# A change to a kernel

A Trainium2 kernel in raw Bass. Each change is traced through the code before it is run; then its result is given, and at the end why.

## The inputs

The reference program's inputs, by name, type and shape:

~~~text
L0_attn_hidden_states: float32 [8, 256, 128]
L0_attn_in_proj_w: float32 [512, 128]
L0_attn_conv_w: float32 [256, 32, 4]
L0_attn_conv_b: float32 [256]
L0_attn_ln_g: float32 [256]
L0_attn_ln_b: float32 [256]
L0_attn_fc_w: float32 [128, 256]
L0_attn_fc_b: float32 [128]
L0_attn_cproj_w: float32 [256, 128]
L0_attn_cproj_b: float32 [256]
L0_attn_out_w: float32 [128, 256]
L0_ffn_gate_w: float32 [8, 128]
L0_ffn_w1: float32 [8, 128, 352]
L0_ffn_w2: float32 [8, 352, 128]
L0_ffn_w3: float32 [8, 128, 352]
L1_attn_Wqkv: float32 [128, 384]
L1_attn_bqkv: float32 [384]
L1_attn_Wout: float32 [128, 128]
L1_attn_bout: float32 [128]
L1_attn_omega: float32 [8, 32]
L1_ffn_w1_w: float32 [512, 128]
L1_ffn_w1_s: float32 [512]
L1_ffn_w2_w: float32 [512, 128]
L1_ffn_w2_s: float32 [512]
L1_ffn_h1_w: float32 [512, 512]
L1_ffn_h1_s: float32 [512]
L1_ffn_h2_w: float32 [512, 512]
L1_ffn_h2_s: float32 [512]
L1_ffn_w3_w: float32 [128, 512]
L1_ffn_w3_s: float32 [128]
~~~

## The kernel

This version passes the check below. Parts that the changes do not touch are left out, as marked.

~~~python
import numpy as np
import concourse.bass as bass
from concourse import mybir
from contextlib import ExitStack
P = 128
BATCHES, SEQ, D = 8, 256, 128
TOKENS = BATCHES * SEQ
TILES = SEQ // P
INNER, TAPS, GROUPS = 256, 4, 8
PAD = TAPS - 1
GROUP_WIDTH = INNER // GROUPS
EXPERTS, TOP_K, HIDDEN = 8, 2, 352
HIDDEN_TILES = -(-HIDDEN // P)
SLOT_TILES = TOKENS * TOP_K // P + EXPERTS - 1
DUMMY_TILES = EXPERTS - 1
FULL_AFTER = ((4, 9), (6, 6))
AHEAD = sum(n for _, n in FULL_AFTER)
PHASE_ENDS = [b for b, _ in FULL_AFTER] + [TOKENS // 256]
PHASE_TILES = [n for _, n in FULL_AFTER] + [SLOT_TILES - AHEAD]
PHASE_FIRST = [sum(PHASE_TILES[:k]) for k in range(len(PHASE_TILES))]
PHASES = len(PHASE_TILES)
STEP_K = TILES * TOP_K
WIDE = D + 2
AT_SCORE, AT_DEST = D, D + 1
ANSWERS = TOKENS * TOP_K + (EXPERTS + DUMMY_TILES) * P
RING = 11
EARLY_BATCHES = 4
FIRST_TILES = TOKENS // BATCHES * EARLY_BATCHES * TOP_K // P + EXPERTS - 1 - FULL_AFTER[0][1]
FIRST_END = AHEAD + FIRST_TILES
REGION = TOKENS + P
ROWS = EXPERTS * REGION + DUMMY_TILES * P
HEADS, FEATS = 16, 32
HEAD_DIM = D // HEADS
GROUP_HEADS = P // FEATS
HEAD_GROUPS = HEADS // GROUP_HEADS
FF = 512
FF_TILES = FF // P
# ... lines 38 to 43 stand in the diff
AT_COUNT = AT_RANK + TILES * EXPERTS
TABLE_STEPS = 16
SPLIT_AT = (15, 17, 19, 21, 27, 29, 31, 33)
EXPERTS_AT = {0: (0, 1), 1: (2, 3), 2: (4, 5), 3: (6,), 4: (7,)}
LOW_FIRST = {2: 2, 3: 4, 4: 6, 5: 7}
LOW_LAST = {1: (0, 1), 2: (3,), 3: (5,)}
C_IDENT, C_BEFORE, C_KVMASK = 0, P, 2 * P
C_IOTA = C_KVMASK + 2 * FEATS
C_BASE = C_IOTA + EXPERTS
C_UPTO = C_BASE + EXPERTS
C_TILE = C_UPTO + EXPERTS * EXPERTS
C_ROW = C_TILE + SLOT_TILES
MEMSETS = 5
C_TINY = C_ROW + SLOT_TILES
C_DEST = C_TINY + 1
C_SPLIT = C_DEST + BATCHES * TILES * TOP_K
C_ALL = C_SPLIT + 3
# ... lines 61 to 74 left out
def wait(engine, semaphore, value):
    if not isinstance(value, int) or value > 0:
        engine.wait_ge(semaphore, value)
def build(nc, A, out):
    fp32, f32r, bf16 = mybir.dt.float32, mybir.dt.float32r, mybir.dt.bfloat16
    u32, i32 = mybir.dt.uint32, mybir.dt.int32
    ALU, ACT, AX = mybir.AluOpType, mybir.ActivationFunctionType, mybir.AxisListType
    ctx = ExitStack()
    with ctx:
        def sb(name, shape, dt=fp32):
            return ctx.enter_context(nc.sbuf_tensor("sb_" + name, shape, dt))
# ... lines 86 to 91 left out
        got_first = sb("got_first", [P, EARLY_BATCHES, TILES, TOP_K, D])
        w_h, fc_wT, cproj, out_wT, fc_g, cproj_bb, w_gate, conv_b = (got_first[:, n // TILES, n % TILES, :, :] for n in range(8))
        w_gate, conv_b = (w.rearrange("p k d -> p (k d)") for w in (w_gate, conv_b))
        rows_of = sb("rows_of", [P, BATCHES, TILES * TOP_K, WIDE])
        rows_by_k = rows_of[:, :, :, :].rearrange("p b (t k) c -> p b t k c", k=TOP_K)
# ... lines 97 to 119 left out
        before = sb("before", [P, P], bf16)
# ... lines 121 to 148 left out
        mid = sb("mid", [P, SEQ])
        res = sb("res", [P, TILES * D])
        x1T = sb("x1T", [P, SEQ])
        stats = sb("stats", [P, TILES, 6])
        mv = sb("mv", [P, TILES, 2])
        veps = sb("veps", [P, TILES])
        minus_half_var, step_of = sb("minus_half_var", [P, TILES]), sb("step_of", [P, TILES])
        rstd = sb("rstd", [P, TILES])
        stats_odd = sb("stats_odd", [P, TILES, 6])
        mv_odd = sb("mv_odd", [P, TILES, 2])
        rstd_odd = sb("rstd_odd", [P, TILES])
        res_of, stats_of, mv_of, rstd_of = (res, work[:, 2, SEQ:]), (stats, stats_odd), (mv, mv_odd), (rstd, rstd_odd)
        stats_h = sb("stats_h", [P, TILES, 6])
        mv_h = sb("mv_h", [P, TILES, 2])
        veps_h = sb("veps_h", [P, TILES])
        rstd_hs = sb("rstd_hs", [P, 2, TILES])
# ... lines 165 to 172 stand in the diff
        either = sb("either", [P, TILES, EXPERTS], bf16)
        earlier = sb("earlier", [P, TILES, EXPERTS], bf16)
        rank_of = sb("rank_of", [P, TILES * TOP_K, EXPERTS])
        row = sb("row", [P, BATCHES, TILES * TOP_K], u32)
        n_tiles_i = sb("n_tiles_i", [P, EXPERTS], i32)
        n_tiles = sb("n_tiles", [P, EXPERTS], i32)
        avail = sb("avail", [P, EXPERTS])
        upto_p = sb("upto_p", [P, EXPERTS, EXPERTS])
        upto = sb("upto", [P, 1 + EXPERTS])
        share = sb("share", [P, EXPERTS])
        taken = sb("taken", [P, 2 * EXPERTS + 1])
        need_i = sb("need_i", [P, EXPERTS], i32)
        need = sb("need", [P, EXPERTS], i32)
        first_share = sb("first_share", [P, EXPERTS])
        upto_2 = sb("upto_2", [P, 1 + 2 * EXPERTS])
        region_2 = sb("region_2", [P, 2 * EXPERTS])
# ... lines 189 to 213 left out
        got_last = w2[:, :, :, :].rearrange("p e h d -> p (e h d)").rearrange("p (n t k d) -> p n t k d", t=TILES, k=TOP_K, d=D)
        def got(b):
            return got_first[:, b, :, :, :] if b < EARLY_BATCHES else got_last[:, b - EARLY_BATCHES, :, :, :]
        x_kept = rows_by_k[:, :, :, 0, 0:D]
# ... lines 218 to 260 left out
        g0 = sems("g0", "x_hi x_lo front gate h mv rstd pre tr pre_tr hT fc mid out res"
                  " mv1 rstd1 x1 kept x1_tr x1T logits choice below exps weigh score"
                  " rank_mm added place row carry sent_0 sent_1 sent_2")
# ... lines 264 to 279 left out
        def _(sp):
# ... lines 281 to 317 left out
            for phase in range(PHASES - 1):
                sp.wait_ge(tb["ready"], phase + 1)
                batches = PHASE_ENDS[phase] - (PHASE_ENDS[phase - 1] if phase else 0)
                sp.wait_ge(sent_of[phase], 16 * TILES * TOP_K * batches)
# ... lines 322 to 331 left out
            sp.wait_ge(sent_of[PHASES - 1], 16 * TILES * TOP_K * (BATCHES - PHASE_ENDS[-2]))
            sp.wait_ge(wt["zero_rows"], 16 * (EXPERTS + 1))
            by_token = answers[0:TOKENS * TOP_K, :].rearrange("(b t p k) d -> b p t (k d)", t=TILES, p=P, k=TOP_K)
# ... lines 335 to 365 left out
        def _(pool):
# ... lines 367 to 384 left out
            def scatter(b, some):
                phase = sum(b >= end for end in PHASE_ENDS)
                for r in some:
                    nc.gpsimd.indirect_dma_start(
                        routed[:, :], bass.IndirectOffsetOnAxis(ap=row[:, b, r:r + 1], axis=0),
# ... lines 390 to 397 left out
            def scatter_some(b, some):
                if live(b, BATCHES):
                    pool.wait_ge(g0["kept"], b + 1)
                    pool.wait_ge(g0["score"], b + 1)
# ... lines 402 to 435 left out
            def scaled_out():
                nc.gpsimd.tensor_tensor(ff_out_w[:, :, :], ff_out[:, :, :],
                                        ff_out_s[:, :].unsqueeze(1).to_broadcast([P, FF_TILES, D]), ALU.mult).then_inc(wt["ff_out"], 1)
# ... lines 439 to 463 left out
            def store_answers(t):
# ... lines 465 to 467 left out
                nc.gpsimd.indirect_dma_start(
                    answers[:, :], bass.IndirectOffsetOnAxis(ap=routed_row(t)[:, AT_DEST:AT_DEST + 1].bitcast(u32), axis=0),
# ... lines 470 to 550 left out
        def _(act):
# ... lines 552 to 569 left out
                wait(act, g0["h"], b)
                nc.scalar.activation(gate[:, :, :], front_ps[b % 2][:, :, INNER:], ACT.Silu).then_inc(g0["gate"], 1)
            high_part(0)
            for t in range(2):
                front_high(t)
            high_part(1)
            def x1_of(b):
                act.wait_ge(g0["x1_tr"], b + 1)
                wait(act, g0["logits"], b)
                nc.scalar.activation(x1T[:, :], ps[:, ROUTE_BANK[b], 0:SEQ], ACT.Copy).then_inc(g0["x1T"], 1)
                act.wait_ge(g0["x1"], b + 1)
                nc.scalar.activation(rows_by_k[:, b, :, 1, 0:D], rows_by_k[:, b, :, 0, 0:D], ACT.Copy).then_inc(g0["kept"], 1)
            def mid_of(b):
                act.wait_ge(g0["pre_tr"], b + 1)
                act.wait_ge(wt["small"], 2)
                wait(act, g0["out"], b)
                nc.scalar.activation(mid[:, :], ps[:, 5, SEQ:], ACT.Silu, bias=fc_bias[:, 0:1]).then_inc(g0["mid"], 1)
# ... lines 587 to 594 stand in the diff
                nc.scalar.activation(hT[:, b % 2, :, :].rearrange("p t f -> p (t f)"), ps[:, 4, :], ACT.Copy).then_inc(g0["hT"], 1)
            def conv_step(i):
                if live(i + 1, BATCHES) and i > 0:
                    high_part(i + 1)
                if live(i - 1, BATCHES):
                    hidden_rows(i - 1)
                if live(i - 3, BATCHES):
                    exps_of(i - 3)
                    nc.scalar.activation(touched[:, :], ones[:, 0:1], ACT.Silu)
                if live(i - 1, BATCHES):
                    mid_of(i - 1)
                gate_of(i)
                if live(i - 2, BATCHES):
                    x1_of(i - 2)
                for e in EXPERTS_AT.get(i, ()):
                    act.wait_ge(ld["w13_a"] if e < EXPERTS // 2 else ld["w13_b"], 16)
                    nc.scalar.activation(w13_hi[:, e, :], w13[:, e, :], ACT.Copy).then_inc(wt["moe_hi"], 1)
            for i in range(BATCHES):
                conv_step(i)
            def high_row(t):
                if live(t, SLOT_TILES):
                    act.wait_ge(mo["tr"], t + 1)
                    wait(act, mo["up"], t - FLY + 1)
                    nc.scalar.activation(rT_hi[:, t % FLY, :], ps[:, 0, 0:P], ACT.Copy).then_inc(mo["hi"], 1)
            def gate_row(u):
                if live(u, SLOT_TILES):
                    act.wait_ge(mo["up"], u + 1)
                    wait(act, mo["hid"], u - FLY + 1)
                    nc.scalar.activation(act1[:, u % FLY, :], ps[:, 2, 0:HIDDEN], ACT.Silu,
                                         scale=routed_row(u)[:, AT_SCORE:AT_SCORE + 1]).then_inc(mo["act1"], 1)
            def answer(u):
                if live(u, SLOT_TILES):
                    act.wait_ge(mo["down"], u + 1)
                    nc.scalar.activation(routed_row(u)[:, 0:D], ps[:, 5, 0:D], ACT.Copy).then_inc(mo["out"], 1)
            hidden_rows(7)
            high_row(0)
# ... lines 631 to 649 stand in the diff
                high_row(t)
                gate_row(t - 1)
                answer(t - 4)
                if t in SPLIT_AT:
                    r = SPLIT_AT.index(t)
                    act.wait_ge(ld["ff_h0"] if r < FF_TILES else ld["ff_h1"], 16)
                    nc.scalar.activation(fh_hi[:, r, :], ff_h[r // FF_TILES][:, r % FF_TILES, :], ACT.Copy).then_inc(wt["ff_hi"], 1)
            for t in range(6, 39):
                expert_step(t)
            def biased_and_squared(b, part):
                if live(b, BATCHES):
                    act.wait_ge(at["qk"], 2 * b + part + 1)
                    wait(act, at["qf"] if part else at["kf"], b)
                    w = 1 - part
                    if b == 0:
                        act.wait_ge(wt["ff_lo"], FF_TILES)
                    nc.scalar.activation(st[:, 2 * part, :], qk_ps(b, part), ACT.Identity, bias=qk_b[:, w:w + 1])
                    nc.scalar.activation(st[:, 2 * part + 1, :], qk_ps(b, part), ACT.Square, bias=qk_b[:, w:w + 1]).then_inc(at["st"], 1)
            def key_exps(b):
                if live(b, BATCHES):
                    act.wait_ge(at["kf"], b + 1)
                    wait(act, at["kv_mm"], b)
                    nc.scalar.activation(kp[:, :, :, :].rearrange("p g t f -> p g (t f)"), features, ACT.Exp).then_inc(at["kp"], 1)
            def query_exps(b):
                if live(b, BATCHES):
                    act.wait_ge(at["qf"], b + 1)
                    wait(act, at["nd"], b)
                    nc.scalar.activation(qp[:, :, :], features, ACT.Exp).then_inc(at["qp"], 1)
# ... lines 678 to 773 left out
        def _(dve):
# ... lines 775 to 800 left out
            def normalise_rows(b, src, mv_, rstd_, sem):
                for t in range(TILES):
                    last = V.scalar_tensor_tensor(x_kept[:, b, t, :], src[:, t * D:(t + 1) * D], mv_[:, t, 0:1],
                                                  rstd_[:, t:t + 1].to_broadcast([P, D]), ALU.subtract, ALU.mult)
# ... lines 805 to 826 left out
            for t in range(2):
                V.tensor_copy(cproj_bb[:, t, :], cproj_b[:, t:t + 1].to_broadcast([P, P])).then_inc(wt["cproj_bb"], 1)
                V.tensor_scalar(fc_g[:, t, :], fc_wT[:, t, :], ln_gb[:, t:t + 1], None, ALU.mult).then_inc(wt["fc_g"], 1)
            dve.wait_ge(ld["const"], 16)
            V.tensor_copy(before[:, :], const[:, C_BEFORE:C_BEFORE + P]).then_inc(wt["before"], 1)
            V.tensor_scalar(base_row[:, :, :], const[:, C_BASE:C_BASE + EXPERTS].unsqueeze(1).to_broadcast([P, TILES, EXPERTS]),
                            ident[:, 0:1], None, ALU.mult).then_inc(wt["before"], 1)
            V.tensor_copy(first_rows[:, :], const[:, C_ROW:C_ROW + max(PHASE_TILES)]).then_inc(wt["before"], 1)
            V.tensor_copy(tiny3[:, :], const[:, C_TINY:C_TINY + 1].to_broadcast([P, 2])).then_inc(at["tiny3"], 1)
# ... lines 836 to 857 left out
            def small_weights():
                dve.wait_ge(wt["small_mm"], 4)
                V.scalar_tensor_tensor(fc_g[:, :, :], ps[:, 2, 0:D].unsqueeze(1).to_broadcast([P, 2, D]), -1.0 / INNER, fc_g[:, :, :],
                                       ALU.mult, ALU.add).then_inc(wt["fc_g"], 1)
                V.tensor_copy(mid_out[:, :], ps[:, 4, 0:D]).then_inc(wt["small"], 1)
                V.tensor_tensor(fc_bias[:, :], ps[:, 6, 0:1], fc_b[:, :], ALU.add).then_inc(wt["small"], 1)
                split3(out_b3[:, :], ps[:, 5, 0:D], out_bias, b_part[:, 0:D], b_rest[:, 0:D], wt["out_b3"])
            iota = const[:, C_IOTA:C_IOTA + EXPERTS]
            base = const[:, C_BASE:C_BASE + EXPERTS]
            logits = [ps[:, n, SEQ:SEQ + TILES * EXPERTS].rearrange("p (t e) -> p t e", e=EXPERTS) for n in ROUTE_BANK]
            rank_ps = [ps[:, n, AT_RANK:AT_RANK + TILES * EXPERTS].rearrange("p (t e) -> p t e", e=EXPERTS) for n in ROUTE_BANK]
            def best(b):
                dve.wait_ge(g0["logits"], b + 1)
                alone(dve, carrier["dve"])
                for t in range(TILES):
                    last = V.max(top[:, t, :], logits[b][:, t, :])
                last.then_inc(g0["choice"], 1)
            def best_at(b):
                dve.wait_ge(g0["choice"], 4 * b + 1)
                alone(dve, carrier["dve"])
# ... lines 878 to 885 stand in the diff
                dve.wait_ge(g0["choice"], 4 * b + 2)
                V.tensor_tensor(by_choice, iota.unsqueeze(1).unsqueeze(1).to_broadcast([P, TILES, TOP_K, EXPERTS]),
                                top_at[:, :, 0:TOP_K].unsqueeze(3).to_broadcast([P, TILES, TOP_K, EXPERTS]),
                                ALU.is_equal).then_inc(g0["choice"], 1)
            def mark_both(b):
                dve.wait_ge(g0["choice"], 4 * b + 3)
                wait(dve, g0["rank_mm"], b)
                V.tensor_tensor(either[:, :, :], by_choice[:, :, 0, :], by_choice[:, :, 1, :], ALU.add).then_inc(g0["choice"], 1)
            def add_first(b):
                dve.wait_ge(g0["choice"], 4 * b + 4)
                wait(dve, g0["carry"], b)
                V.tensor_tensor(earlier[:, 1, :], earlier[:, 0, :], either[:, 0, :], ALU.add).then_inc(g0["added"], 1)
            count_ps = [ps[:, n, AT_COUNT:AT_COUNT + EXPERTS] for n in ROUTE_BANK]
            def read_counts(b):
                phase = PHASE_ENDS.index(b + 1)
                if phase == 0:
                    dve.wait_ge(wt["before"], 10)
                    V.tensor_scalar(need_i[:, :], count_ps[b], float(P - 1), None, ALU.add).then_inc(tb["rest"], 1)
                else:
                    dve.wait_ge(tb["step"], TABLE_STEPS * phase)
                if b == BATCHES - 1:
                    V.tensor_tensor(ends[:, :], count_ps[b], base, ALU.add).then_inc(tb["ends"], 1)
                V.tensor_scalar(n_tiles_i[:, :], count_ps[b], float(P - 1) if b == BATCHES - 1 else 0.0, None, ALU.add).then_inc(tb["step"], 1)
            tri = const[:, C_UPTO:C_UPTO + EXPERTS * EXPERTS].rearrange("p (a b) -> p a b", b=EXPERTS)
            def share_tiles(phase):
                at = TABLE_STEPS * phase
                dve.wait_ge(tb["step"], at + 1)
                V.tensor_scalar(n_tiles[:, :], n_tiles_i[:, :], P.bit_length() - 1, None, ALU.logical_shift_right).then_inc(tb["step"], 1)
                dve.wait_ge(tb["step"], at + 2)
                V.tensor_tensor(avail[:, :], n_tiles[:, :], taken[:, 0:EXPERTS], ALU.subtract).then_inc(tb["step"], 1)
                dve.wait_ge(tb["step"], at + 3)
                V.tensor_tensor(upto_p[:, :, :], tri, avail[:, :].unsqueeze(1).to_broadcast([P, EXPERTS, EXPERTS]), ALU.mult).then_inc(tb["step"], 1)
                dve.wait_ge(tb["step"], at + 4)
                V.reduce_sum(upto[:, 1:], upto_p[:, :, :], axis=AX.X).then_inc(tb["step"], 1)
                dve.wait_ge(tb["step"], at + 5)
                V.tensor_scalar(upto[:, 1:], upto[:, 1:], float(PHASE_TILES[phase]), None, ALU.min).then_inc(tb["step"], 1)
                dve.wait_ge(tb["step"], at + 6)
                V.tensor_tensor(share[:, :], upto[:, 1:], upto[:, 0:EXPERTS], ALU.subtract).then_inc(tb["step"], 1)
            def list_tiles(phase):
                at, n = TABLE_STEPS * phase + 7, PHASE_TILES[phase]
                mine = slice(PHASE_FIRST[phase], PHASE_FIRST[phase] + n)
                dve.wait_ge(tb["step"], at)
                V.tensor_tensor(past[:, 0:n, :], upto[:, 1:].unsqueeze(1).to_broadcast([P, n, EXPERTS]),
                                const[:, C_TILE:C_TILE + n].unsqueeze(2).to_broadcast([P, n, EXPERTS]), ALU.is_le).then_inc(tb["step"], 1)
                V.scalar_tensor_tensor(skip_rows[:, :], share[:, :], -float(P), region_step[:, :], ALU.mult, ALU.add).then_inc(tb["step"], 1)
                dve.wait_ge(tb["step"], at + 2)
                V.tensor_tensor(past_rows[:, 0:n, :], past[:, 0:n, :], skip_rows[:, :].unsqueeze(1).to_broadcast([P, n, EXPERTS]),
                                ALU.mult).then_inc(tb["step"], 1)
                V.reduce_sum(expert_f[:, 0:n], past[:, 0:n, :], axis=AX.X).then_inc(tb["step"], 1)
                dve.wait_ge(tb["step"], at + 3)
                V.reduce_sum(start_f[:, 0:n], past_rows[:, 0:n, :], axis=AX.X).then_inc(tb["step"], 1)
                dve.wait_ge(tb["step"], at + 4)
                V.tensor_scalar(expert_t[:, mine], expert_f[:, 0:n], float(EXPERTS - 1), None, ALU.min)
                dve.wait_ge(tb["step"], at + 5)
                V.tensor_tensor(start_t[:, mine], start_f[:, 0:n], first_rows[:, 0:n], ALU.add).then_inc(tb["ready"], 1)
                V.tensor_tensor(taken[:, 0:EXPERTS], taken[:, 0:EXPERTS], share[:, :], ALU.add).then_inc(tb["step"], 1)
                dve.wait_ge(tb["step"], at + 6)
                V.tensor_tensor(region_step[:, :], taken[:, 1:EXPERTS + 1], taken[:, 0:EXPERTS], ALU.subtract).then_inc(tb["step"], 1)
                dve.wait_ge(tb["ready"], phase + 1)
                V.tensor_scalar(first_rows[:, :], const[:, C_TILE:C_TILE + max(PHASE_TILES)], taken[:, 0:1], float(P), ALU.add,
                                ALU.mult).then_inc(tb["step"], 1)
                dve.wait_ge(tb["step"], at + 7)
                V.tensor_scalar(region_step[:, :], region_step[:, :], float(P), float(REGION), ALU.mult, ALU.add).then_inc(tb["step"], 1)
            def first_shares():
                dve.wait_ge(tb["rest"], 1)
                V.tensor_scalar(need[:, :], need_i[:, :], P.bit_length() - 1, None, ALU.logical_shift_right).then_inc(tb["rest"], 1)
                dve.wait_ge(tb["step"], TABLE_STEPS * (PHASES - 1))
                dve.wait_ge(tb["rest"], 2)
                V.tensor_tensor(first_share[:, :], need[:, :], taken[:, 0:EXPERTS], ALU.subtract).then_inc(tb["rest"], 1)
                dve.wait_ge(tb["rest"], 3)
                V.tensor_scalar(first_share[:, :], first_share[:, :], 0.0, None, ALU.max).then_inc(tb["rest"], 1)
                dve.wait_ge(tb["rest"], 4)
                V.tensor_tensor(taken[:, EXPERTS:2 * EXPERTS], taken[:, 0:EXPERTS], first_share[:, :], ALU.add).then_inc(tb["rest"], 1)
            def first_steps():
                dve.wait_ge(tb["rest"], 5)
                V.tensor_tensor(upto_p[:, :, :], tri, first_share[:, :].unsqueeze(1).to_broadcast([P, EXPERTS, EXPERTS]), ALU.mult).then_inc(tb["rest"], 1)
                V.tensor_tensor(step_2[:, :], taken[:, 1:], taken[:, 0:2 * EXPERTS], ALU.subtract).then_inc(tb["rest"], 1)
                dve.wait_ge(tb["rest"], 6)
                V.reduce_sum(upto_2[:, 1:EXPERTS + 1], upto_p[:, :, :], axis=AX.X).then_inc(tb["rest"], 1)
                dve.wait_ge(tb["rest"], 7)
                V.tensor_tensor(step_2[:, 0:EXPERTS], step_2[:, 0:EXPERTS], first_share[:, :], ALU.subtract).then_inc(tb["rest"], 1)
                dve.wait_ge(tb["rest"], 9)
                V.scalar_tensor_tensor(step_2[:, :], step_2[:, :], float(P), region_2[:, :], ALU.mult, ALU.add).then_inc(tb["rest"], 1)
            def share_rest():
                at = TABLE_STEPS * (PHASES - 1)
                dve.wait_ge(tb["step"], at + 1)
                V.tensor_scalar(n_tiles[:, :], n_tiles_i[:, :], P.bit_length() - 1, None, ALU.logical_shift_right).then_inc(tb["step"], 1)
                dve.wait_ge(tb["rest"], 10)
                dve.wait_ge(tb["step"], at + 2)
                V.tensor_tensor(share[:, :], n_tiles[:, :], taken[:, EXPERTS:2 * EXPERTS], ALU.subtract).then_inc(tb["step"], 1)
                dve.wait_ge(tb["step"], at + 3)
                V.tensor_tensor(upto_p[:, :, :], tri, share[:, :].unsqueeze(1).to_broadcast([P, EXPERTS, EXPERTS]), ALU.mult).then_inc(tb["step"], 1)
                V.scalar_tensor_tensor(step_2[:, EXPERTS:], share[:, :], -float(P), step_2[:, EXPERTS:], ALU.mult, ALU.add).then_inc(tb["step"], 1)
                dve.wait_ge(tb["step"], at + 4)
                V.reduce_sum(upto_2[:, EXPERTS + 1:], upto_p[:, :, :], axis=AX.X).then_inc(tb["step"], 1)
                dve.wait_ge(tb["step"], at + 6)
                V.tensor_scalar(upto_2[:, EXPERTS + 1:], upto_2[:, EXPERTS + 1:], upto_2[:, EXPERTS:EXPERTS + 1], None, ALU.add).then_inc(tb["step"], 1)
# ... lines 983 to 991 left out
            def rest_past(at, n, regions):
                dve.wait_ge(g0["tr"], BATCHES)
                dve.wait_ge(tb["step"], at)
                V.tensor_tensor(past_2, upto_2[:, 1:].unsqueeze(1).to_broadcast([P, n, regions]),
                                const[:, C_TILE:C_TILE + n].unsqueeze(2).to_broadcast([P, n, regions]), ALU.is_le).then_inc(tb["step"], 1)
                dve.wait_ge(tb["step"], at + 1)
                V.tensor_tensor(past_rows_2, past_2, step_2[:, :].unsqueeze(1).to_broadcast([P, n, regions]), ALU.mult).then_inc(tb["step"], 1)
            def rest_sums(at, n):
                V.reduce_sum(expert_f[:, 0:n], past_2, axis=AX.X).then_inc(tb["step"], 1)
                dve.wait_ge(tb["step"], at + 2)
                V.reduce_sum(start_f[:, 0:n], past_rows_2, axis=AX.X).then_inc(tb["step"], 1)
            def rest_list(at, n, regions, mine):
                dve.wait_ge(tb["step"], at + 3)
                V.tensor_scalar(expert_i[:, 0:n], expert_f[:, 0:n], float(regions - 1), None, ALU.min).then_inc(tb["step"], 1)
                dve.wait_ge(tb["step"], at + 5)
                V.tensor_scalar(expert_t[:, mine], expert_i[:, 0:n], EXPERTS - 1, None, ALU.bitwise_and)
# ... lines 1008 to 1014 stand in the diff
                                ALU.mult).then_inc(g0["place"], 1)
                V.tensor_tensor(earlier[:, 0, :], earlier[:, 1, :], either[:, 1, :], ALU.add).then_inc(g0["carry"], 1)
                dve.wait_ge(g0["place"], b + 1)
                with nc.allow_low_precision(reason="one term of the sum is a whole number, the rest are zero"):
# ... lines 1019 to 1033 stand in the diff
                V.tensor_tensor(rank_of[:, :, :].rearrange("p (t k) e -> p t k e", k=TOP_K), by_choice,
                                rank_ps[b].unsqueeze(2).to_broadcast([P, TILES, TOP_K, EXPERTS]),
                                ALU.mult).then_inc(g0["place"], 1)
                dve.wait_ge(g0["weigh"], 2 * b + 1)
                V.reciprocal(rdenom[:, :], denom[:, :]).then_inc(g0["weigh"], 1)
                V.tensor_tensor(earlier[:, 0, :], earlier[:, 1, :], either[:, 1, :], ALU.add).then_inc(g0["carry"], 1)
                dve.wait_ge(g0["place"], b + 1)
# ... lines 1041 to 1047 stand in the diff
                dve.wait_ge(g0["gate"], b + 1)
                wait(dve, g0["tr"], b)
                V.tensor_tensor(h[:, :, :], front_ps[b % 2][:, :, 0:INNER], gate[:, :, :], ALU.mult).then_inc(g0["h"], 1)
            def scaled_product(b):
                dve.wait_ge(g0["fc"], b + 1)
                dve.wait_ge(g0["rstd"], 2 * (b + 1))
                wait(dve, g0["pre_tr"], b)
                for t in range(TILES):
                    cols = slice(t * D, (t + 1) * D)
                    last = V.tensor_scalar(pre[:, cols], ps[:, 5, cols], rstd_hs[:, b % 2, t:t + 1], None, ALU.mult)
                last.then_inc(g0["pre"], 1)
            def residual(b):
                dve.wait_ge(g0["out"], b + 1)
                wait(dve, g0["x1"], b - 1)
                if b == 0:
                    dve.wait_ge(ld["x_tok"], 16)
                V.tensor_tensor(res_of[b % 2][:, 0:SEQ], ps[:, 7, 0:SEQ], x_in[:, b, :], ALU.add).then_inc(g0["res"], 1)
# ... lines 1065 to 1067 left out
            def first_norm(b):
                dve.wait_ge(g0["rstd1"], 2 * (b + 1))
                for t in range(TILES):
                    last = V.tensor_scalar(x_kept[:, b, t, :], res_of[b % 2][:, t * D:(t + 1) * D], mv_of[b % 2][:, t, 0:1],
                                           rstd_of[b % 2][:, t:t + 1], ALU.subtract, ALU.mult)
                last.then_inc(g0["x1"], 1)
# ... lines 1074 to 1088 left out
            def conv_step(i):
# ... lines 1090 to 1097 left out
                if live(i - 1, BATCHES):
                    scaled_product(i - 1)
                if live(i - 3, BATCHES):
                    weigh_and_place(i - 3)
                if live(i - 2, BATCHES):
                    first_norm(i - 2)
                if i - 2 == PHASE_ENDS[0]:
                    share_tiles(0)
# ... lines 1106 to 1110 left out
                if i - 2 == PHASE_ENDS[0]:
                    list_tiles(0)
            for i in range(BATCHES):
                conv_step(i)
            def low_row(t):
                if live(t, SLOT_TILES):
                    dve.wait_ge(mo["hi"], t + 1)
                    wait(dve, mo["up"], t - FLY + 1)
                    V.tensor_tensor(rT_lo[:, t % FLY, :], ps[:, 0, 0:P], rT_hi[:, t % FLY, :].bitcast(fp32),
                                    ALU.subtract).then_inc(mo["lo"], 1)
            def gated_row(u):
                if live(u, SLOT_TILES):
                    dve.wait_ge(mo["act1"], u + 1)
                    if u == 0:
                        dve.wait_ge(wt["hid_zero"], 1)
                    wait(dve, mo["hid_tr"], u - FLY + 1)
                    V.scalar_tensor_tensor(hid[:, u % FLY, 0:HIDDEN], ps[:, 3 + u % 2, 0:HIDDEN], routed_row(u)[:, AT_SCORE:AT_SCORE + 1],
                                           act1[:, u % FLY, :], ALU.mult, ALU.mult).then_inc(mo["hid"], 1)
            def turned_row(u):
                if live(u, SLOT_TILES):
                    dve.wait_ge(mo["hid_tr"], u + 1)
# ... lines 1132 to 1172 stand in the diff
                low_row(t)
                gated_row(t - 1)
                turned_row(t - 3)
                if t - 1 in SPLIT_AT:
                    r = SPLIT_AT.index(t - 1)
                    dve.wait_ge(wt["ff_hi"], r + 1)
                    V.tensor_tensor(fh_lo[:, r, :], ff_h[r // FF_TILES][:, r % FF_TILES, :], fh_hi[:, r, :].bitcast(fp32),
                                    ALU.subtract).then_inc(wt["ff_lo"], 1)
                if t - 2 in SPLIT_AT:
                    r = SPLIT_AT.index(t - 2)
                    dve.wait_ge(wt["ff_lo"], r + 1)
                    odd_part(r, fh_lo[:, r, :])
                if t == 31:
                    dve.wait_ge(wt["fi_lo"], 1)
                    odd_part(2 * FF_TILES, fi_lo.rearrange("p k o -> p (k o)"))
            for t in range(7, 10):
# ... lines 1189 to 1195 left out
            def odd_count():
                dve.wait_ge(wt["odd_mm"], 1)
                V.tensor_reduce(odd_i[:, :], ps[0:FEATS, 3, 0:2 * FF_TILES + 1], axis=AX.X, op=ALU.max).then_inc(wt["odd_i"], 1)
# ... lines 1199 to 1218 left out
            def own_sums(b):
                if live(b, BATCHES):
# ... lines 1221 to 1225 left out
                    V.tensor_tensor(kvT.rearrange("p g (h d) -> p g h d", d=HEAD_DIM),
                                    own.unsqueeze(2).to_broadcast([P, HEAD_GROUPS, GROUP_HEADS, HEAD_DIM]),
                                    const[:, C_KVMASK:C_KVMASK + FEATS].rearrange("p (h d) -> p h d", d=HEAD_DIM).unsqueeze(1).to_broadcast(
# ... lines 1229 to 1390 left out
        def _(pe):
# ... lines 1392 to 1467 left out
            def rank_of_rows(b):
                pe.wait_ge(g0["added"], b + 1)
                if b + 1 in PHASE_ENDS:
                    count_rows(b)
                dst = ps[:, ROUTE_BANK[b], AT_RANK:AT_RANK + TILES * EXPERTS]
                mm(dst, ones_bf[:, :], base_row[:, :, :].rearrange("p t e -> p (t e)"), start=True, stop=False)
                mm(dst, before[:, :], either[:, :, :].rearrange("p t e -> p (t e)"), start=False, stop=False)
                mm(dst, ones_bf[:, :], earlier[:, :, :].rearrange("p t e -> p (t e)"), start=False, stop=True)\
                    .then_inc(g0["rank_mm"], 1)
# ... lines 1477 to 1480 left out
            def x1_transposes(b):
                pe.wait_ge(g0["x1"], b + 1)
                if b < BATCHES - 1:
                    wait(pe, g0["place"], b)
                for t in range(TILES):
                    last = transpose(ps[:, ROUTE_BANK[b], t * P:(t + 1) * P], x_kept[:, b, t, :], ident)
                last.then_inc(g0["x1_tr"], 1)
            def projection(b):
                pe.wait_ge(g0["hT"], b + 1)
                wait(pe, g0["mid"], b)
                for t in range(TILES):
                    for k in range(2):
                        last = mm(ps[:, 5, t * D:(t + 1) * D], hT[:, b % 2, t, k * P:(k + 1) * P], fc_g[:, k, :], start=k == 0, stop=k == 1)
                last.then_inc(g0["fc"], 1)
# ... lines 1495 to 1500 left out
            def conv_step(i):
# ... lines 1502 to 1512 left out
                if live(i - 1, BATCHES):
                    projection(i - 1)
                if live(i - 3, BATCHES):
                    rank_of_rows(i - 3)
# ... lines 1517 to 1522 left out
                if live(i - 2, BATCHES):
                    x1_transposes(i - 2)
# ... lines 1525 to 1546 left out
            def row_transpose(t):
                if live(t, SLOT_TILES):
                    pe.wait_ge(mo_in[t % FLY], 16 * (t // FLY + 1))
                    wait(pe, mo["lo"], t)
                    transpose(ps[:, 0, 0:P], routed_row(t)[:, 0:D], ident).then_inc(mo["tr"], 1)
            def up_products(u):
                if live(u, SLOT_TILES):
                    e = expert_of[u]
                    if u == 0:
                        pe.wait_ge(wt["moe_lo"], EXPERTS)
                    if u == SLOT_TILES - 1:
                        pe.wait_ge(mo["lo"], u + 1)
                    wait(pe, mo["act1"], u)
                    wait(pe, mo["hid"], u - 1)
                    for w in range(2):
                        cols = slice(w * HIDDEN, (w + 1) * HIDDEN)
                        last = mm3(ps[:, 3 + u % 2 if w else 2, 0:HIDDEN], (rT_hi[:, u % FLY, :], rT_lo[:, u % FLY, :]),
                                   (w13_hi[:, e, cols], w13_lo[:, e, cols]), True, True)
                    last.then_inc(mo["up"], 1)
                    load_expert(u + 1)
                    address_of_down(u - 3)
            def hidden_transposes(u):
                if live(u, SLOT_TILES):
                    pe.wait_ge(mo["hid"], u + 1)
                    wait(pe, mo["hidT"], u)
                    for k in range(HIDDEN_TILES):
                        last = transpose(ps[:, 1, k * P:(k + 1) * P], hid[:, u % FLY, k * P:(k + 1) * P], ident)
                    last.then_inc(mo["hid_tr"], 1)
            def down_product(u):
                if live(u, SLOT_TILES):
                    e = expert_of[u]
                    if u == 0:
                        pe.wait_ge(ld["w2"], 16)
                    if u == SLOT_TILES - 1:
                        pe.wait_ge(mo["hidT"], u + 1)
                    wait(pe, mo["out"], u)
                    for k in range(HIDDEN_TILES):
                        last = mm(ps[:, 5, 0:D], hidT[:, u % FLY, k * P:(k + 1) * P], w2[:, e, k, :],
                                  start=k == 0, stop=k == HIDDEN_TILES - 1)
# ... lines 1586 to 1617 stand in the diff
                hidden_transposes(t - 3)
                down_product(t - 4)
            for t in range(6, 39):
                expert_step(t)
            def odd_weights():
                pe.wait_ge(wt["odd_any"], 2 * FF_TILES + 2)
                pe.wait_ge(mo["hid"], SLOT_TILES)
                mm(ps[0:FEATS, 3, 0:2 * FF_TILES + 1], ones[:, :], odd_any[:, :], start=True, stop=True).then_inc(wt["odd_mm"], 1)
            def x2_transposes(b):
                if live(b, BATCHES):
                    pe.wait_ge(at["x2"], b + 1)
                    wait(pe, at["x2T"], b)
                    wait(pe, at["x3_lo"], b - 4)
                    if b == 0:
                        pe.wait_ge(g0["x1T"], BATCHES)
                        pe.wait_ge(g0["row"], BATCHES)
                        pe.wait_ge(tb["ready"], PHASES)
# ... lines 1635 to 1690 left out
            def query_products(b):
                if live(b, BATCHES):
# ... lines 1693 to 1697 left out
                    for a in range(2):
                        if a:
                            for g in range(HEAD_GROUPS):
                                mm(ps[32 * g:32 * g + 32, 3, SEQ:2 * SEQ], ones_bf[:, 0:32], tiny3[:, 0:1].to_broadcast([P, SEQ]), start=True, stop=False)
# ... lines 1702 to 1877 left out
def layouts(a):
# ... lines 1879 to 1913 left out
    for n in range(HEADS):
        rows_of_head, place = slice(n * HEAD_DIM, (n + 1) * HEAD_DIM), n % GROUP_HEADS
        om[rows_of_head, 0, place * FEATS:(place + 1) * FEATS] = a["L1_attn_omega"]
        om[rows_of_head, 1, place * FEATS:(place + 1) * FEATS] = -0.5
# ... lines 1918 to 1939 left out
    c[:, C_DEST:C_SPLIT] = (np.arange(BATCHES * TILES)[None, :, None] * P * TOP_K + np.arange(P)[:, None, None] * TOP_K
                          + np.arange(TOP_K)[None, None, :]).reshape(P, -1).astype(np.uint32).view(f)
# ... lines 1942 to 1945 left out
    pad[:, AT_DEST] = (TOKENS * TOP_K + np.arange(len(pad))).astype(np.uint32).view(f)
# ... lines 1947 to 1961 left out
~~~

## The check

Each version is built for the chip and then run in the instruction-level simulator with its race detector on. The run must end, and the outputs must be finite and agree with the reference within bounds. A version can fail by a data race, a semaphore race, a deadlock, NaN or inf, wrong values, a read of memory that it has not written, or a refusal by the build. The simulator fills memory that was never written with NaN and refuses most reads of bytes that still belong to an earlier tile.

## Change 1, to the kernel above

~~~diff
--- before.py
+++ after.py
@@ -38,6 +38,7 @@
 ATTENTION_STEPS, MLP_LAG = 12, 3
 EARLY = 2
 FLY = 3
+ROUTED_AT_ONCE = 3
 EPS = 1e-5
 ROUTE_BANK = (6, 6, 6, 6, 6, 6, 6, 7)
 AT_RANK = SEQ + 32
@@ -165,8 +166,7 @@
         rstd_h = rstd_hs[:, 0, :]
         top = sb("top", [P, TILES, EXPERTS])
         top_at = sb("top_at", [P, TILES, EXPERTS], u32)
-        below = sb("below", [P, TILES, EXPERTS])
-        exps = sb("exps", [P, TILES, EXPERTS])
+        below_of = sb("below", [P, ROUTED_AT_ONCE, TILES, EXPERTS])
         denom = sb("denom", [P, TILES])
         rdenom = sb("rdenom", [P, TILES])
         chosen = sb("chosen", [P, TILES * TOP_K, EXPERTS])
@@ -587,8 +587,7 @@
             def exps_of(b):
                 if live(b, BATCHES):
                     act.wait_ge(g0["below"], b + 1)
-                    wait(act, g0["score"], b)
-                    nc.scalar.activation(exps[:, :, :], below[:, :, :], ACT.Exp).then_inc(g0["exps"], 1)
+                    nc.scalar.activation(below_of[:, b % ROUTED_AT_ONCE, :, :], below_of[:, b % ROUTED_AT_ONCE, :, :], ACT.Exp).then_inc(g0["exps"], 1)
             def hidden_rows(b):
                 act.wait_ge(g0["tr"], b + 1)
                 wait(act, g0["out"], b - 1)
@@ -631,19 +630,18 @@
             mid_of(7)
             high_row(1)
             gate_row(0)
-            exps_of(5)
             high_row(2)
+            gate_row(1)
             x1_of(6)
-            exps_of(6)
-            gate_row(1)
             high_row(3)
             gate_row(2)
             x1_of(7)
             high_row(4)
             gate_row(3)
             answer(0)
+            for b in range(5, BATCHES):
+                exps_of(b)
             high_row(5)
-            exps_of(7)
             gate_row(4)
             answer(1)
             def expert_step(t):
@@ -878,8 +876,8 @@
                 for t in range(TILES):
                     last = V.max_index(top_at[:, t, :], top[:, t, :], logits[b][:, t, :])
                 last.then_inc(g0["choice"], 1)
-                wait(dve, g0["exps"], b)
-                V.tensor_tensor(below[:, :, :], top[:, :, :], top[:, :, 0:1].to_broadcast([P, TILES, EXPERTS]),
+                wait(dve, g0["score"], b - ROUTED_AT_ONCE + 1)
+                V.tensor_tensor(below_of[:, b % ROUTED_AT_ONCE, :, :], top[:, :, :], top[:, :, 0:1].to_broadcast([P, TILES, EXPERTS]),
                                 ALU.subtract).then_inc(g0["below"], 1)
             by_choice = chosen[:, :, :].rearrange("p (t k) e -> p t k e", k=TOP_K)
             def mark(b):
@@ -1008,7 +1006,7 @@
                 V.tensor_tensor(start_t[:, mine], start_f[:, 0:n], first_rows[:, 0:n], ALU.add).then_inc(tb["ready"], 1)
             def place(b):
                 dve.wait_ge(g0["rank_mm"], b + 1)
-                if b + 1 in PHASE_ENDS:
+                if b + 1 in PHASE_ENDS[:-1]:
                     read_counts(b)
                 V.tensor_tensor(rank_of[:, :, :].rearrange("p (t k) e -> p t k e", k=TOP_K), by_choice,
                                 rank_ps[b].unsqueeze(2).to_broadcast([P, TILES, TOP_K, EXPERTS]),
@@ -1019,15 +1017,15 @@
                     V.reduce_sum(row[:, b, :], rank_of[:, :, :], axis=AX.X).then_inc(g0["row"], 1)
             def weigh(b):
                 dve.wait_ge(g0["exps"], b + 1)
-                V.reduce_sum(denom[:, :], exps[:, :, :], axis=AX.X).then_inc(g0["weigh"], 1)
+                V.reduce_sum(denom[:, :], below_of[:, b % ROUTED_AT_ONCE, :, :], axis=AX.X).then_inc(g0["weigh"], 1)
                 dve.wait_ge(g0["weigh"], 2 * b + 1)
                 V.reciprocal(rdenom[:, :], denom[:, :]).then_inc(g0["weigh"], 1)
                 dve.wait_ge(g0["weigh"], 2 * b + 2)
-                V.tensor_tensor(rows_by_k[:, b, :, :, AT_SCORE], exps[:, :, 0:TOP_K],
+                V.tensor_tensor(rows_by_k[:, b, :, :, AT_SCORE], below_of[:, b % ROUTED_AT_ONCE, :, 0:TOP_K],
                                 rdenom[:, :].unsqueeze(2).to_broadcast([P, TILES, TOP_K]), ALU.mult).then_inc(g0["score"], 1)
             def weigh_and_place(b):
                 dve.wait_ge(g0["exps"], b + 1)
-                V.reduce_sum(denom[:, :], exps[:, :, :], axis=AX.X).then_inc(g0["weigh"], 1)
+                V.reduce_sum(denom[:, :], below_of[:, b % ROUTED_AT_ONCE, :, :], axis=AX.X).then_inc(g0["weigh"], 1)
                 dve.wait_ge(g0["rank_mm"], b + 1)
                 if b + 1 in PHASE_ENDS:
                     read_counts(b)
@@ -1041,7 +1039,7 @@
                 with nc.allow_low_precision(reason="one term of the sum is a whole number, the rest are zero"):
                     V.reduce_sum(row[:, b, :], rank_of[:, :, :], axis=AX.X).then_inc(g0["row"], 1)
                 dve.wait_ge(g0["weigh"], 2 * b + 2)
-                V.tensor_tensor(rows_by_k[:, b, :, :, AT_SCORE], exps[:, :, 0:TOP_K],
+                V.tensor_tensor(rows_by_k[:, b, :, :, AT_SCORE], below_of[:, b % ROUTED_AT_ONCE, :, 0:TOP_K],
                                 rdenom[:, :].unsqueeze(2).to_broadcast([P, TILES, TOP_K]), ALU.mult).then_inc(g0["score"], 1)
             h_flat = h[:, :, :].rearrange("p t f -> p (t f)")
             def gated(b):
@@ -1132,41 +1130,42 @@
                     wait(dve, mo["down"], u - FLY + 1)
                     V.tensor_copy(hidT[:, u % FLY, :], ps[:, 1, 0:HIDDEN_TILES * P]).then_inc(mo["hidT"], 1)
             choose(5)
+            scaled_product(7)
+            low_row(0)
             residual(6)
-            low_row(0)
-            scaled_product(7)
             place(5)
-            first_norm(6)
             low_row(1)
             gated_row(0)
+            first_norm(6)
             residual(7)
-            weigh(5)
             low_row(2)
+            gated_row(1)
+            first_norm(7)
             choose(6)
-            first_norm(7)
-            share_tiles(1)
-            gated_row(1)
             low_row(3)
-            list_tiles(1)
-            place(6)
             gated_row(2)
             turned_row(0)
-            first_shares()
-            weigh(6)
+            place(6)
             low_row(4)
             choose(7)
             gated_row(3)
             turned_row(1)
-            first_steps()
+            place(7)
+            weigh(5)
+            weigh(6)
+            weigh(7)
+            share_tiles(1)
             low_row(5)
-            place(7)
-            share_rest()
             gated_row(4)
             turned_row(2)
-            weigh(7)
+            list_tiles(1)
+            first_shares()
+            first_steps()
             low_row(6)
             gated_row(5)
             turned_row(3)
+            read_counts(7)
+            share_rest()
             def odd_part(n, lo):
                 V.reduce_max(odd[:, n:n + 1], lo.bitcast(u32), axis=AX.X).then_inc(wt["odd_any"], 1)
             def expert_step(t):
@@ -1586,32 +1585,32 @@
                     last.then_inc(mo["down"], 1)
             transposes(7)
             load_expert(0)
+            projection(7)
             row_transpose(0)
-            projection(7)
             rank_of_rows(5)
             pre_transposes(7)
             row_transpose(1)
             up_products(0)
             output(7)
-            x1_transposes(6)
             row_transpose(2)
             up_products(1)
+            x1_transposes(6)
+            row_transpose(3)
+            hidden_transposes(0)
+            up_products(2)
             gate_logits(6)
-            row_transpose(3)
-            up_products(2)
-            hidden_transposes(0)
             x1_transposes(7)
-            rank_of_rows(6)
             row_transpose(4)
+            hidden_transposes(1)
+            down_product(0)
             up_products(3)
             gate_logits(7)
-            hidden_transposes(1)
-            down_product(0)
-            row_transpose(5)
-            rank_of_rows(7)
-            up_products(4)
+            rank_of_rows(6)
             hidden_transposes(2)
             down_product(1)
+            row_transpose(5)
+            up_products(4)
+            rank_of_rows(7)
             def expert_step(t):
                 row_transpose(t)
                 up_products(t - 1)
~~~

### Trace

1. The hunks in order.
   - `ROUTED_AT_ONCE = 3` is new.
   - `below` and `exps` become `below_of`, `[P, 3, TILES, EXPERTS]` in SBUF.
   - `exps_of` runs in place in slot `b % 3` and loses `wait(act, g0["score"], b)`.
   - ACT's prologue moves `gate_row(1)` up and puts `exps_of(5..7)` after `answer(0)`.
   - `best_at` waits `score >= b - 2` instead of `exps >= b`.
   - `place` skips `read_counts` for the last phase.
   - `weigh` and `weigh_and_place` read the slot.
   - DVE's prologue is reordered, with an explicit `read_counts(7)`.
   - PE's prologue is reordered. Banks touched are 0 to 7.

2. Slots. b=0, 1, 2 take slots 0, 1, 2 with waits on -2, -1, 0, which are skipped. b=3 takes slot 0 and waits `score >= 1`, so batch 0's last reader has finished. b=5 takes slot 2 and waits 3, b=6 slot 0 and waits 4, b=7 slot 1 and waits 5. Batch 4's score comes from `weigh_and_place(4)` in `conv_step(7)`. The slot is filled by the subtract (`below`), then by ACT's Exp (`exps`), and read after `exps >= b + 1`. The chain holds without ACT's removed wait. Growth is 64 bytes per partition, and fp32 SBUF operands are legal on both engines.

3. Did the removed waits also protect `top`, `denom` and `rdenom`? The subtract reads `top` after `choice` 4b+2 is issued. `mark` then raises 4b+3 and `mark_both` waits for it. The Trainium skill (PSUM page) states that VectorE's queue is strict FIFO, so the later marked instruction follows the subtract, and `best(b+1)` comes after that wait. In back-to-back `weigh(5)`, `weigh(6)`, the sum rewrites `denom` after `weigh >= 12`. The reciprocal rewrites `rdenom` after `weigh >= 13`, raised by a sum queued behind the score multiply that read it. Closed on that in-order queue.

4. `by_choice`, `either` and `earlier`. DVE runs choose(5), place(5), choose(6), place(6), choose(7), place(7), so each `chosen` is read before its rewrite. `weigh` needs only the slot. `mark_both(7)` waits `rank_mm >= 7`, and `add_first(7)` waits `carry >= 7` from `place(6)`.

5. Table counts. `PHASE_ENDS` is [4, 6, 8], and `[:-1]` keeps 6, so `place(5)` still reads counts: `step` 16 to 17. `share_tiles(1)` adds 6 (23) and `list_tiles(1)` adds 9 (32). `first_shares` waits 32 and takes `rest` from 1 to 5; `first_steps` adds 5 (10). `read_counts(7)` waits 32 and raises 33, which `share_rest` awaits together with `rest >= 10`. `n_tiles_i` is rewritten only after `share_tiles(1)` used it. `upto_p` in `first_steps` follows step 32. Counts agree with `TABLE_STEPS`.

6. Count columns in bank 7 are read later now. `rank_mm >= 8` was waited for in `place(7)`. PE afterwards uses banks 0, 1, 2, 3, 4 and 5 in the expert work, and `x2_transposes(0)` waits `tb["ready"] >= PHASES`, which comes after `share_rest`. ACT's bank 7 read in `x1_of(7)` precedes logits 8. Nothing meets it.

7. Implied PE waits. Except for the last tile, `up_products(u)` has no `lo` wait of its own; it leans on `row_transpose(u+1)`. The new order rt1/up0, rt2/up1, rt3/up2, rt4/up3, rt5/up4 keeps this. `down_product(u)` leans on the `hidT` wait in `hidden_transposes(u+1)`: ht1/dp0, ht2/dp1, then ht3/dp2 in step 6. Kept.

8. Banks in the new order. `x1_transposes(6)` waits `place >= 6`, so DVE has read bank 6's ranks and counts. `x1_transposes(7)` waits `x1 >= 8`, after residual(7)'s bank 7 read. Up product 1 in bank 4 follows `projection(7)`, which waited `hT >= 8`. Down product 0 in bank 5 follows output(7), whose lines are left out, and therefore `mid_of(7)`, as in the old order. `rank_of_rows(6)` and `(7)` wait for `added`, after the logits are read.

9. Cycle over three queues, first part. PE transposes(7), projection(7), rt0; choose(5) gives rank 5; DVE `scaled_product(7)` gives pre_transposes; ACT does high 0, `mid_of(7)`. DVE low 0 releases rt1 and up0; residual(6), place(5), low 1, gate 0 and gated 0 follow. output(7) frees residual(7), then low 2. up1 needs `act1 >= 1`. x1t6 needs `first_norm(6)`. rt3 needs `lo >= 3`, ht0 `hid >= 1`, up2 `act1 >= 2` from `gate_row(1)`, which now comes before `x1_of(6)`. All are available.

10. Second part. gate_logits(6) has `x1T` 7, so choose(6) runs, then low 3, gated 2, turned 0. PE's x1t7, rt4 (`lo >= 4`), ht1 (`hidT >= 1`), dp0, up3 (`act1 >= 3`), gate_logits(7) (`x1T` 8), rank 6 proceed. DVE place(6), low 4, choose(7), gated 3 (gate 3 from up3), turned 1 free ht2. dp1 needs `out >= 1` from `answer(0)`, which stands before the Exps. rt5, up4, rank 7 then free place(7). Exps 5 to 7 need `below` 8, already given, so weigh(5..7) run. Later, turned 3 needs ht3 in step 6, which needs `lo >= 6` and `hidT >= 3`, both earlier on DVE. No cycle.

11. Do Pool and SP queues close one? `scatter_some(5)` waits `score >= 6`, now after `first_norm(7)`. If Pool makes `rstd1` for batch 7 behind that scatter, DVE would stall; the lines that make `rstd1` and Pool's order are left out. SP needs ready 2 for tile 9 onward (`PHASE_FIRST[1]` is 9), while the prologue uses tiles 0 to 6. Nothing printed forms a cycle.

12. Weighing: slots, counts, implied waits and banks all close. The riskiest new access is the rewrite of a `below_of` slot, closed by `wait(dve, g0["score"], b - ROUTED_AT_ONCE + 1)`. The residual risk is the unseen Pool order against the late `weigh(5)`. The forecast is a pass.

Verdict before the run: it passes the check (chance of passing: 79 in 100).

### Result

The version passed the check.

## Why change 1 passed

A near version deadlocked:

~~~text
DeadlockException: Deadlock detected!
simulate(): machine quiescent with 15 timeline(s) still parked — deadlock:
  Core 0: PE waits for DVE, DVE waits for PE.
  The program has branches, so an instruction said to be still to come may never run.
  Core 0: PE is stuck at I-4601 (Matmult, kernel.py:1571): mo_hidT (Sem187) is 0 and must be >= 1. DVE I-2712 (TensorCopy, kernel.py:1131) would add 1, but comes 3 instructions after I-2707, where DVE is stuck; 38 more instructions would add to it.
[cut]
~~~

From that version to this one:

~~~diff
--- before.py
+++ after.py
@@ -1007,5 +1007,5 @@
             def place(b):
                 dve.wait_ge(g0["rank_mm"], b + 1)
-                if b + 1 in PHASE_ENDS:
+                if b + 1 in PHASE_ENDS[:-1]:
                     read_counts(b)
                 V.tensor_tensor(rank_of[:, :, :].rearrange("p (t k) e -> p t k e", k=TOP_K), by_choice,
@@ -1145,6 +1145,6 @@
             low_row(3)
             gated_row(2)
+            turned_row(0)
             place(6)
-            turned_row(0)
             low_row(4)
             choose(7)
@@ -1165,4 +1165,5 @@
             gated_row(5)
             turned_row(3)
+            read_counts(7)
             share_rest()
             def odd_part(n, lo):
~~~

The easiest break is the order of `turned_row(0)` and `place(6)` on DVE.
PE now runs `hidden_transposes(1)` before `rank_of_rows(6)`. The first needs `mo["hidT"]` at 1, which `turned_row(0)` raises; the second raises `rank_mm` to 7, which `place(6)` awaits. With `turned_row(0)` printed before `place(6)`, the chain has no cycle.

The near version had `place(6)` first. Its message shows PE at `mo_hidT` 0, needing 1, and the adding TensorCopy behind the point where DVE is stuck. That point is likely `dve.wait_ge(g0["rank_mm"], b + 1)` in `place(6)`; the message does not name it. The kernel before the change also had `place(6)` first, but its PE queue put `rank_of_rows(6)` ahead of `hidden_transposes(1)`.

The near version held a second stall, not run: `place(7)` would call `read_counts(7)`, which waits `step` >= 32, while `share_tiles(1)` and `list_tiles(1)`, which bring it from 17 to 32, stand later on the same queue. `PHASE_ENDS[:-1]` and the later `read_counts(7)` remove it.

The rule comes from the code and the message: a wait must not stand ahead, in its own queue, of work on which its increment depends.

On a chip. No chip run of this version is shown, and a pass in the simulator leaves that open.

The trace in hindsight. Step 10 decided it: it walks "gated 2, turned 0", then `ht1 (hidT >= 1)`, then rank 6, then `place(6)`, the very chain the near version broke. Step 5 closes the other risk: `step` goes 17, 23, 32 before `read_counts(7)` makes 33. Slots, `weigh` and `rest` counts and bank orders recount correctly. Steps 8 and 11 rested partly on left-out lines; step 11 left Pool's order against the late `weigh(5)` open, and the pass settles that for the simulated run only.

To carry over. When prologues of two in-order queues are reordered together, pair each moved wait with its increment and check that nothing ahead of the increment depends on work behind the wait; recount cumulative semaphore totals where a counting step such as `read_counts` moves.
